# A change to a kernel

A Trainium2 kernel in raw Bass. Each change is traced through the code before it is run; then its result is given, and at the end why.

## The inputs

From the reference program:

~~~python
kernel_name = 'mk_decoder_preln_d1_seqx_r4_9a8624'
~~~

The reference program's inputs, by name, type and shape:

~~~text
x: float32 [8, 512, 256]
ctx_1024: float32 [8, 64, 256]
itok_BxS_8_8191: int32 [8, 512]
itok_BxS2_1_8191: int32 [8, 64]
mask_BxSxS2_if1: int32 [8, 512, 64]
L0_attn_Wq: float32 [256, 256]
L0_attn_Wk: float32 [256, 256]
L0_attn_Wv: float32 [256, 256]
L0_attn_Wf: float32 [256, 256]
L0_attn_g_norm_w: float32 [64]
L0_attn_Wo: float32 [256, 256]
L0_xattn_W_q: float32 [256, 256]
L0_xattn_W_k: float32 [256, 256]
L0_xattn_W_v: float32 [256, 256]
L0_xattn_W_o: float32 [256, 256]
L0_ffn_Wr: float32 [256, 8]
L0_ffn_W1: float32 [8, 256, 1024]
L0_ffn_W3: float32 [8, 256, 1024]
L0_ffn_W2: float32 [8, 1024, 256]
~~~

## The kernel

This version passes the check below. Parts that the changes do not touch are left out, as marked.

~~~python
from contextlib import ExitStack
import concourse.bass as bass
import numpy as np
from concourse import mybir
ALU = mybir.AluOpType
ACT = mybir.ActivationFunctionType
AX = mybir.AxisListType
F32 = mybir.dt.float32
I32 = mybir.dt.int32
U32 = mybir.dt.uint32
F32R = mybir.dt.float32r
BF16 = mybir.dt.bfloat16
P = 128
B, T, D = 8, 512, 256
NCH = B * T // P
CPB = T // P
KT = D // P
H, M = 4, 64
# ... lines 19 to 21 left out
XH, XD, KL = 16, 16, 64
HPT = P // XD
PAIRS = XH // 2
VW = 2 * XD + 2
XSCALE = 1.0 / 4.0
HIDDEN = 1.0e38
E, F, TOPK = 8, 1024, 2
CAP = -(-B * T * TOPK * 5 // (4 * E))
SLOTS = E * CAP
GS = 256
# ... lines 32 to 38 left out
PARTS = 3
ONES_AT = KL
PLACES_AT = KL + PARTS
# ... lines 42 to 48 left out
def decoder_layer(nc, x, qpos, kpos, mask, ctx_t, wq, wk, wv, wf, gnorm, wo,
                  xwq_t, xwk_t, xwv_t, xwo_t, wr, w1, w3, w2, out):
    key_dram = nc.dram_tensor("key_biases", (3, B * XH, KL), BF16, kind="Internal").ap()
    query_dram = nc.dram_tensor("query_places", (NCH, PARTS * PARTS, P), BF16, kind="Internal").ap()
    xe_dram = nc.dram_tensor("expert_rows", (SLOTS, ROW), F32, kind="Internal").ap()
    ctx = ExitStack()
    with ctx:
        def sb(name, shape, dt=F32):
            return ctx.enter_context(nc.sbuf_tensor(name, shape, dt))
        def sem(name):
            return ctx.enter_context(nc.semaphore(name))
        ident = sb("ident", [P, P])
        half = sb("half", [P, P])
        neg_half = sb("neg_half", [P, 4])
        idle_v, idle_g = sb("idle_v", [P, 1]), sb("idle_g", [P, 3])
        before_experts = ExitStack()
        def setup(name, shape, dt=F32):
            return before_experts.enter_context(nc.sbuf_tensor(name, shape, dt))
        slope_of, slope = setup("slope_of", [P, B, XH]), setup("slope", [P, 1])
        kp_i = setup("kp_i", [P, KL], I32)
        kp, kp_top, kb = setup("kp", [P, KL]), setup("kp_top", [P, 1]), setup("kb", [P, PARTS, KL])
        kb_part = setup("kb_part", [P, PARTS, KL], BF16)
        sl, sl_part = setup("sl", [P, PARTS, XH]), setup("sl_part", [P, PARTS, XH], BF16)
        sl_wide = setup("sl_wide", [P, PARTS, XH, KL], BF16)
        qp_i, qp = setup("qp_i", [P, NCH], I32), setup("qp", [P, NCH])
        qp_row = setup("qp_row", [P, PARTS, P])
        qp_part = setup("qp_part", [P, PARTS, P], BF16)
# ... lines 76 to 80 left out
        def part1(name, shape, dt=F32):
            return tiles1.enter_context(nc.sbuf_tensor(name, shape, dt))
        causal = part1("causal", [P, P])
        tri_half = part1("tri_half", [P, P])
        ones = part1("ones", [P, P])
        before = part1("before", [P, P], BF16)
# ... lines 87 to 89 left out
        pair_of = part1("pair_of", [P, 2])
        slopes = part1("slopes", [P, XH])
        expert_no = part1("expert_no", [P, E])
        w_in = part1("w_in", [P, KT, 4 * D])
        wo_raw = part1("wo_raw", [P, KT, D])
        gn = part1("gn", [P, 1])
        wo_s = part1("wo_s", [P, KT, D])
        xw = part1("xw", [P, 4, KT, D])
        wr_s = part1("wr_s", [P, KT, E])
        ctx_s = part1("ctx_s", [P, KT, B * KL])
        ctx2 = raw[0][:, :, :].rearrange("p k (b i n) -> p k b i n", b=B, i=2)
        key_rows = part1("key_rows", [P, XH, KL], BF16)
# ... lines 102 to 104 left out
        k_all = part1("k_all", [P, KT, B * KL])
        v_all = part1("v_all", [P, B, PAIRS, VW])
        xin = part1("xin", [P, 4, D])
        f_st, f_mv, f_var, f_rstd = (part1(t, [P, w]) for t, w in (("f_st", 6), ("f_mv", 2), ("f_var", 1), ("f_rstd", 1)))
# ... lines 109 to 151 left out
        both = part1("both", [P, E], BF16)
        taken = part1("taken", [P, E])
# ... lines 154 to 156 left out
        base = part1("base", [P, 2])
# ... lines 158 to 170 left out
        banks = ctx.enter_context(nc.psum_tensor("banks", [P, 8 * 512], F32))
        bank = [banks[:, i * 512:(i + 1) * 512] for i in range(8)]
        turns = [
# ... lines 174 to 176 left out
            [("vf", 0), ("ks_cols", 0), ("logits", 0), ("r_cols", 3)],
            [("o_cols", 1), ("values", 2), ("sums", 0)],
            [("x_scores0", 2), ("p_cols", 0)],
            [("x_scores1", 2), ("gates", 0), ("y", 1), ("e_cols1", 2), ("xq", 1)],
# ... lines 181 to 189 stand in the diff
            sem("parts_stored"), sem("sl_landed"), sem("key_rows_landed"), sem("places_landed"))
        small_made, ctx_doubled, ctx_mm, v_made = sem("small_made"), sem("ctx_doubled"), sem("ctx_mm"), sem("v_made")
        k_made = sem("k_made")
        x_landed = [sem(f"x_landed{i}") for i in range(4)]
        mask_landed = [sem(f"mask_landed{i}") for i in range(2)]
        def sems(names):
            return [sem(t) for t in names.split()]
        f_stats, f_vared, f_rstded, f_normed, f_cols_mm, f_cols_ok, qk_mm, vf_mm = sems(
# ... lines 198 to 202 left out
        logits_mm, lg_ok, lgm_ok, lgd_ok, be_ok, bsum_ok, brec_ok, bp_ok, p_mm, p_ok, mix_mm, mix_ok = sems(
            "logits_mm lg_ok lgm_ok lgd_ok be_ok bsum_ok brec_ok bp_ok p_mm p_ok mix_mm mix_ok")
# ... lines 205 to 231 left out
                def run(lag, work):
                    n = b * CPB + c - lag
                    if not isinstance(n, int) or 0 <= n < NCH:
                        work(n, (c - lag) % CPB, b + (c - lag) // CPB)
# ... lines 236 to 265 left out
        def splits(d, j, f):
            e, g = 2 * d + j // GPE, j % GPE
            if g in (1, 2, 3) and f in (3, 6) and not is_last(e, E - 1):
                return e + 1, (g - 1) * 2 + (f == 6)
            return None
        def later(n, k):
# ... lines 272 to 279 stand in the diff
        @block.sync
        def _(sp):
            def feat(w):
# ... lines 283 to 294 stand in the diff
            sp.dma_start(gn[M:2 * M, :], gcol).then_inc(w_landed, 16)
            for j, w in ((0, xwq_t), (3, xwo_t)):
                sp.dma_start(xw[:, j, :, :], feat(w)).then_inc(w_landed, 16)
            sp.dma_start(wr_s[:, :, :], feat(wr)).then_inc(w_landed, 16)
            sp.dma_start(qp_i[:, :], qpos).then_inc(w_landed, 16)
            for b in range(B):
                sp.dma_start(kp_i[b * XH:(b + 1) * XH, :], kpos[b:b + 1, :].to_broadcast([XH, KL])).then_inc(w_landed, 16)
# ... lines 302 to 313 left out
            def load_key_rows(b):
                if later(b, 1):
                    sp.wait_ge(xs_mm, b * CPB)
                sp.dma_start(key_rows[ONES_AT:ONES_AT + PARTS, :, :], key_dram[:, bass.ds(b * XH, XH), :])\
                  .then_inc(key_rows_landed, 16)
            def load_places(n):
                if later(n, 1):
# ... lines 321 to 339 stand in the diff
            def step(b, c, x_on=True):
# ... lines 341 to 351 left out
                if c == 1 and later(b, 1):
                    load_key_rows(b)
                if later(s, X2_LAG):
# ... lines 355 to 363 stand in the diff
                for c in range(CPB):
# ... lines 365 to 389 left out
        def _(pool):
            pool.memset(empty[:, :], 0.0).then_inc(consts_made, 1)
            pool.wait_ge(consts_made, 1)
            pool.iota(empty[:, D:D + 1], [[0, 1]], base=SPARE, channel_multiplier=1,
# ... lines 394 to 422 stand in the diff
            pool.affine_select(out=slope_of[:, :, :],
                               in_=slopes[:, :].rearrange("p (b h) -> p b h", b=1).to_broadcast([P, B, XH]),
                               compare_op=ALU.is_equal, fill=0.0, base=0, pattern=[[-XH, B], [-1, XH]],
# ... lines 426 to 432 stand in the diff
            pool.wait_ge(consts_step, CONSTS)
            for j in range(PARTS):
                if j == 0:
                    pool.tensor_scalar(sl[:, 0, :], slopes[:, :], -1.0, None, ALU.mult).then_inc(sl_step, 1)
                else:
                    pool.tensor_tensor(sl[:, j, :], sl[:, j - 1, :], sl_part[:, j - 1, :], ALU.subtract).then_inc(sl_step, 1)
                pool.wait_ge(sl_step, 3 * j + 1)
                pool.tensor_copy(sl_part[:, j, :], sl[:, j, :]).then_inc(sl_step, 1)
# ... lines 441 to 455 stand in the diff
                power(n, r_var, r_rstd, r_vared, r_rstded, r_normed)
            def head_power(n, c, b):
                power(n, b_ms, b_rms, ms_ok, rms_ok, bw_ok)
# ... lines 459 to 487 left out
            def send_rows(n, c, b):
# ... lines 489 to 492 left out
                hold(0)
                for k in range(2):
                    pool.indirect_dma_start(
# ... lines 496 to 503 stand in the diff
                run(1, keys)
# ... lines 505 to 511 left out
            def add_rows(g, par):
                pool.wait_ge(y_ok, g + 1)
                for a in range(2):
# ... lines 515 to 518 left out
                    pool.indirect_dma_start(
                        out=out, out_offset=bass.IndirectOffsetOnAxis(ap=token[par][a][:, :], axis=0),
                        in_=y_s[:, par, a, :], in_offset=None, compute_op=ALU.add).then_inc(added, 16)
# ... lines 522 to 524 left out
            pool.wait_ge(added, NG * 32)
# ... lines 526 to 531 stand in the diff
                act.wait_ge(ready, n + 1)
                act.activation(dst, src, ACT.Copy, scale=amount).then_inc(done, 1)
# ... lines 534 to 538 left out
                evacuate(n, x_xnt[:, :, :], two(tile["x_cols"][:, 0:D]), x_cols_mm, xq_mm, x_cols_ok)
# ... lines 540 to 543 left out
                act.activation(query_rows[0:KL, :], tile["x_cols"][0:KL, D:D + P], ACT.Copy).then_inc(query_rows_ok, 1)
# ... lines 545 to 552 left out
            def ks_columns(n, c, b):
# ... lines 554 to 557 left out
                act.activation(s_t[:, :, :], two(tile["ks_cols"][:, D:2 * D]), ACT.Copy).then_inc(ks_ok, 1)
            def e_columns(n, c, b):
# ... lines 560 to 562 left out
                for k in range(2):
# ... lines 564 to 569 stand in the diff
                act.wait_ge(vf_mm, n + 1)
# ... lines 571 to 573 left out
                act.activation(v_s[:, c % 2, :], tile["vf"][:, 0:D], ACT.Copy).then_inc(v_ok, 1)
# ... lines 575 to 616 left out
                act.activation(b_sq[:, :, :], tile["read"][:, 0:D].rearrange("p (h m) -> p h m", h=H), ACT.Square)\
# ... lines 618 to 628 left out
            def step(run):
# ... lines 630 to 635 left out
                run(0, gates)
# ... lines 637 to 642 stand in the diff
                run(3, r_columns)
# ... lines 644 to 687 left out
        def _(dve):
            dve.memset(tile["sums"], 0.0)
            for t in (*hk, *hv):
# ... lines 691 to 742 stand in the diff
                hold()
# ... lines 744 to 747 left out
                dve.tensor_scalar(var[:, :], mv[:, 1:2], EPS, None, ALU.add).then_inc(vared_s, 1)
            def norm(n, src, dst, mv, rstd, rstded_s, normed_s):
                dve.wait_ge(rstded_s, n + 1)
                dve.tensor_scalar(dst, src, mv[:, 0:1], rstd[:, 0:1], ALU.subtract, ALU.mult).then_inc(normed_s, 1)
            def wide(t, n):
                return t.rearrange("p (h a) -> p h a", a=1).to_broadcast([P, t.shape[1], n])
            def heads(t):
                return t.rearrange("p (h m) -> p h m", h=H)
# ... lines 756 to 761 stand in the diff
            def f_norm(n, c, b):
                if later(n, 1):
                    dve.wait_ge(f_cols_mm, n)
                norm(n, xin[:, c, :], f_xn[:, :], f_mv, f_rstd, f_rstded, f_normed)
# ... lines 766 to 789 left out
            def start_states(n, c, b):
                if later(n, 1):
                    dve.wait_ge(z_ok, n)
                if later(n, 2):
                    dve.wait_ge(read_mm, n - 1)
                dve.wait_ge(decay_mm, n + 1)
                if c == 0:
                    dve.memset(hk[c % 2][:, :, :], 0.0)
                    dve.memset(hv[c % 2][:, :, :], 0.0).then_inc(h_ok, 1)
                else:
                    for i in range(2):
                        own = (slice(M * i, M * i + M), slice(0, 2), slice(M * i, M * i + M))
                        dve.tensor_tensor(hk[c % 2][own], zk[own], two(decay[:, :])[own], ALU.mult)
                        last = dve.tensor_tensor(
                            hv[c % 2][own], zv[own],
                            two(tile["decay_cols"][:, 0:D])[M * i:M * i + M, :, 0:1].to_broadcast([M, 2, M]), ALU.mult)
                    last.then_inc(h_ok, 1)
# ... lines 807 to 811 left out
            def causal_scores(n, c, b):
                if later(n, 1):
                    dve.wait_ge(logits_mm, n)
                dve.wait_ge(scores_mm, n + 1)
                dve.tensor_tensor(a_s[:, :, :].rearrange("p (m i) t -> p i m t", i=2), two_banks, causal_h, ALU.mult)\
                   .then_inc(a_ok, 1)
# ... lines 818 to 820 left out
                dve.tensor_tensor(lg[:, :, :], heads(tile["logits"][:, 0:D]), heads(up[:, c % 2, :]), ALU.mult).then_inc(lg_ok, 1)
# ... lines 822 to 833 left out
            def softmax_sum(n, c, b):
                dve.wait_ge(be_ok, n + 1)
                dve.tensor_reduce(b_sum[:, :], b_e[:, :, :], AX.X, ALU.add).then_inc(bsum_ok, 1)
                dve.wait_ge(bsum_ok, n + 1)
                dve.reciprocal(b_rec[:, :], b_sum[:, :]).then_inc(brec_ok, 1)
            def causal_mix(n, c, b):
                if later(n, 1):
                    dve.wait_ge(read_mm, n)
                dve.wait_ge(mix_mm, n + 1)
                dve.tensor_tensor(bt_s[:, :, :].rearrange("p (m i) t -> p i m t", i=2), two_banks, causal_h, ALU.mult)\
                   .then_inc(mix_ok, 1)
# ... lines 845 to 864 left out
                dve.tensor_tensor(b_o[:, :, :], heads(tile["read"][:, 0:D]), wide(b_w[:, :], M), ALU.mult)\
# ... lines 866 to 887 left out
                                  tile["values"][:, 0:PAIRS * VW].rearrange("p (j n) -> p j n", n=VW)[:, :, 2 * XD:VW],
# ... lines 889 to 897 left out
                    tile["values"][:, 0:PAIRS * VW].rearrange("p (j n) -> p j n", n=VW)[:, :, 0:2 * XD]
# ... lines 899 to 905 left out
                dve.tensor_tensor(x2[:, c % 2, :], tile["xy"][:, 0:D], x1[:, c % 2, :], ALU.add).then_inc(x2_ok, 1)
# ... lines 907 to 943 left out
            def places(n, c, b):
# ... lines 945 to 963 left out
                dve.tensor_tensor(slot_f[:, :], pos[:, :], base[:, :], ALU.add).then_inc(route_step, 1)
                dve.wait_ge(route_step, n * ROUTE_STEPS + 9)
                dve.tensor_copy(r_xn[:, c % 2, 0, D + 1:ROW], r_p[:, :])
# ... lines 967 to 975 stand in the diff
                run(2, x_maximum)
# ... lines 977 to 981 left out
                run(4, places)
# ... lines 983 to 1001 stand in the diff
                hi, lo = w_s[par][m]
                dve.tensor_tensor(lo[:, i, :], raw[m][:, i, :], hi[:, i, :], ALU.subtract).then_inc(w_lo_ok, 1)
# ... lines 1004 to 1065 left out
        def _(pe):
            def flip(dst, tiles, done):
                for i, t in enumerate(tiles):
                    last = pe.transpose(dst[0:t.shape[1], i * P:(i + 1) * P], t, ident[:, :])
                last.then_inc(done, 1)
            def product(dst, pairs):
                for i, (lhs, rhs) in enumerate(pairs):
                    last = pe.matmul(dst, lhs, rhs, start=(i == 0), stop=(i == len(pairs) - 1))
# ... lines 1074 to 1106 stand in the diff
                            [(w_in[:, k, m * P:(m + 1) * P], f_xnt[:, k, :]) for k in range(KT)])
                product(tile["qk"][:, D:2 * D], [(f_xnt[:, k, :], w_in[:, k, D:2 * D]) for k in range(KT)])\
                    .then_inc(qk_mm, 1)
# ... lines 1110 to 1119 left out
            def ks_columns(n, c, b):
                pe.wait_ge(s_ok, n + 1)
                pe.wait_ge(qk_ok, n + 1)
                bank_left(pe, "ks_cols", n)
# ... lines 1124 to 1129 stand in the diff
                        i, cols = h % 2, slice(h * M, (h + 1) * M)
                        last = product(tile["sums"][M * i:M * i + M, a * D + h * M:a * D + (h + 1) * M],
                                       [(keys[:, c % 2, cols], rows[:, c % 2, cols])])
                last.then_inc(sums_mm, 1)
            def by_pair(names, keys, queries):
                for m in range(PAIRS1):
                    for i in range(2):
                        rows = slice(M * i, M * i + M)
                        last = product(tile[names[i]][:, m * P:(m + 1) * P], [(keys[rows, m, :], queries[rows, m, :])])
                return last
            def scores(n, c, b):
                pe.wait_ge(kt_ok, n + 1)
                for name in ("scores0", "scores1"):
                    bank_left(pe, name, n)
                by_pair(("scores0", "scores1"), k_t, q_t[:, c % 2, :, :]).then_inc(scores_mm, 1)
            def with_states(dst, queries, states, weights, rows, weights_ok, n):
                for m in range(PAIRS1):
# ... lines 1147 to 1149 left out
                    for h in (2 * m, 2 * m + 1):
                        cols = slice(h * M, (h + 1) * M)
                        last = pe.matmul(dst[:, cols], weights[:, h, :], rows[:, cols], start=False, stop=(h % 2 == 1))
                return last
            def logits(n, c, b):
                pe.wait_ge(h_ok, n + 1)
                bank_left(pe, "logits", n)
                last = with_states(tile["logits"], q_t[:, c % 2, :, :], hk[c % 2], a_s, s_s[:, c % 2, :], a_ok, n)
# ... lines 1158 to 1163 stand in the diff
                pe.wait_ge(p_ok, n + 1)
                for name in ("mix0", "mix1"):
                    bank_left(pe, name, n)
                by_pair(("mix0", "mix1"), s_t, p_t).then_inc(mix_mm, 1)
            def read_out(n, c, b):
                pe.wait_ge(p_ok, n + 1)
                bank_left(pe, "read", n)
                last = with_states(tile["read"], p_t, hv[c % 2], bt_s, v_s[:, c % 2, :], mix_ok, n)
                last.then_inc(read_mm, 1)
            def o_columns(n, c, b):
                pe.wait_ge(bo_ok, n + 1)
                bank_left(pe, "o_cols", n)
# ... lines 1176 to 1186 stand in the diff
                pe.wait_ge(x_cols_ok, n + 1)
                bank_left(pe, "xq", n)
                for m in range(2):
                    last = product(tile["xq"][:, m * P:(m + 1) * P],
                                   [(xw[:, 0, k, m * P:(m + 1) * P], x_xnt[:, k, :]) for k in range(KT)])
                last.then_inc(xq_mm, 1)
# ... lines 1193 to 1225 left out
                    last = product(tile["values"][:, j * VW:(j + 1) * VW], [(e_t[:, j, :], v_bd[:, j, :])])
# ... lines 1227 to 1234 left out
                product(tile["xy"][:, 0:D], [(xo_t[:, k, :], xw[:, 3, k, :]) for k in range(KT)]).then_inc(xy_mm, 1)
# ... lines 1236 to 1239 left out
            def r_logits(n, c, b):
                pe.wait_ge(r_cols_ok, n + 1)
                bank_left(pe, "r_logits", n)
                product(tile["r_logits"][:, 0:E], [(r_xnt[:, k, :], wr_s[:, k, :]) for k in range(KT)]).then_inc(rlg_mm, 1)
            def counts(n, c, b):
                pe.wait_ge(both_ok, n + 1)
# ... lines 1246 to 1258 stand in the diff
                run(3, x_project_o)
# ... lines 1260 to 1268 stand in the diff
                run(0, p_columns)
# ... lines 1270 to 1276 stand in the diff
                if later(g, 1):
                    pe.wait_ge(xet_ok, g)
                flip(bank[0], [xe[:, par, a, k * P:(k + 1) * P] for k in range(KT) for a in range(2)], xet_mm)
# ... lines 1280 to 1339 left out
~~~

## The check

Each version is built for the chip and then run in the instruction-level simulator with its race detector on. The run must end, and the outputs must be finite and agree with the reference within bounds. A version can fail by a data race, a semaphore race, a deadlock, NaN or inf, wrong values, a read of memory that it has not written, or a refusal by the build. The simulator fills memory that was never written with NaN and refuses most reads of bytes that still belong to an earlier tile. The race detector takes semaphore waits and drains, with what follows from them, as order. Queue order serves between TensorE's matmuls and transposes, except in the row-tile case below; on another engine it does not order a compute instruction's write after an earlier compute instruction's read, whatever the distance. It also counts as data races, when nothing orders them, two engines on one PSUM bank and 32-partition quadrant, reads included; two matmuls from different row tiles of one tiling mode into one bank and quadrant; and two Pool instructions in which different Q7 cores both read or both write the same 16 partitions, the cores being counted from each operand's start partition. A wait on an engine's compute instruction covers its earlier compute instructions. Most reads of SBUF or PSUM bytes last written under another tensor's name are refused, padding included.

## Change 1, to the kernel above

~~~diff
--- before.py
+++ after.py
@@ -181,9 +181,12 @@
             [("r_logits", 4), ("xy", 3), ("x_cols", 1)],
         ]
         tile = {t: bank[i][:, :] for i, turn in enumerate(turns) for t, _ in turn}
+        KEYS_AT = ("x_cols", "read")
+        VALUES_AT = ("values", "p_cols", "x_cols", "read")
         x_scores_all = banks[:, 5 * 512:7 * 512].rearrange("p (h k) -> p h k", h=XH)
         two_banks = banks[:, 512:3 * 512].rearrange("p (i c) -> p i c", i=2)[:, :, 0:D].rearrange("p i (m t) -> p i m t", m=2)
         consts_made, w_landed, ctx_landed, zeros_sent = sem("consts_made"), sem("w_landed"), sem("ctx_landed"), sem("zeros_sent")
+        vf_landed, qk_landed, chunk_consts = sem("vf_landed"), sem("qk_landed"), sem("chunk_consts")
         consts_step = sem("consts_step")
         kb_step, sl_step, qp_step, qp_mm = sem("kb_step"), sem("sl_step"), sem("qp_step"), sem("qp_mm")
         parts_stored, sl_landed, key_rows_landed, places_landed = (
@@ -272,8 +275,9 @@
             return not isinstance(n, int) or n >= k
         def is_last(n, last):
             return isinstance(n, int) and n == last
-        CONSTS = 20 + XH
-        W_LOADS = 11 + B
+        CONSTS = 11 + XH
+        W_LOADS = 7 + B
+        CHUNK_CONSTS = 9
         x_rows = x.rearrange("b (c p) d -> (b c p) d", p=P)
         mask_rows = mask.rearrange("b t k -> (b t) k")
         block = ctx.enter_context(nc.Block())
@@ -283,12 +287,12 @@
                 return w.rearrange("(k p) n -> p k n", p=P)
             def load_x(n, c):
                 sp.dma_start(xin[:, c, :], x_rows[bass.ds(n * P, P), :]).then_inc(x_landed[c], 16)
+            load_x(0, 0)
+            for j, w, landed in ((2, wv, vf_landed), (3, wf, vf_landed), (0, wq, qk_landed), (1, wk, qk_landed)):
+                sp.dma_start(w_in[:, :, j * D:(j + 1) * D], feat(w)).then_inc(landed, 16)
             sp.dma_start(ctx_s[:, :, :], feat(ctx_t)).then_inc(ctx_landed, 16)
             for j, w in ((1, xwk_t), (2, xwv_t)):
                 sp.dma_start(xw[:, j, :, :], feat(w)).then_inc(ctx_landed, 16)
-            load_x(0, 0)
-            for j, w in enumerate((wq, wk, wv, wf)):
-                sp.dma_start(w_in[:, :, j * D:(j + 1) * D], feat(w)).then_inc(w_landed, 16)
             sp.dma_start(wo_raw[:, :, :], feat(wo)).then_inc(w_landed, 16)
             gcol = gnorm.rearrange("(m a) -> m a", a=1)
             sp.dma_start(gn[0:M, :], gcol).then_inc(w_landed, 16)
@@ -321,19 +325,20 @@
                     sp.wait_ge(xs_mm, n)
                 sp.dma_start(query_rows[PLACES_AT:BIAS_ROWS, :], query_dram[bass.ds(n, 1), :, :].rearrange("a r t -> (a r) t"))\
                   .then_inc(places_landed, 16)
-            sp.wait_ge(consts_step, CONSTS)
-            for j in range(PARTS):
-                sp.wait_ge(sl_step, 3 * j + 3)
-                rows = slice(PLACES_AT + j * PARTS, PLACES_AT + (j + 1) * PARTS)
-                sp.dma_start(key_rows[rows, :, :], sl_wide[0:PARTS, j, :, :]).then_inc(sl_landed, 16)
-            sp.wait_ge(kb_step, 9)
-            sp.dma_start(key_dram.rearrange("i p k -> p i k"), kb_part[:, :, :]).then_inc(parts_stored, 16)
-            sp.wait_ge(qp_step, 7)
-            for j in range(PARTS):
-                sp.dma_start(query_dram[:, j * PARTS:(j + 1) * PARTS, :], qp_part[0:NCH, :, :]).then_inc(parts_stored, 16)
-            sp.wait_ge(parts_stored, 64)
-            load_key_rows(0)
-            load_places(0)
+            def key_biases():
+                sp.wait_ge(consts_step, CONSTS)
+                for j in range(PARTS):
+                    sp.wait_ge(sl_step, 3 * j + 3)
+                    rows = slice(PLACES_AT + j * PARTS, PLACES_AT + (j + 1) * PARTS)
+                    sp.dma_start(key_rows[rows, :, :], sl_wide[0:PARTS, j, :, :]).then_inc(sl_landed, 16)
+                sp.wait_ge(kb_step, 9)
+                sp.dma_start(key_dram.rearrange("i p k -> p i k"), kb_part[:, :, :]).then_inc(parts_stored, 16)
+                sp.wait_ge(qp_step, 7)
+                for j in range(PARTS):
+                    sp.dma_start(query_dram[:, j * PARTS:(j + 1) * PARTS, :], qp_part[0:NCH, :, :]).then_inc(parts_stored, 16)
+                sp.wait_ge(parts_stored, 64)
+                load_key_rows(0)
+                load_places(0)
             def store_x2(n, par):
                 sp.wait_ge(x2_ok, n + 1)
                 sp.dma_start(out[bass.ds(n * P, P), :], x2[:, par, :]).then_inc(x2_stored[par], 16)
@@ -355,9 +360,11 @@
                     store_x2(s - X2_LAG, (c - X2_LAG) % 2)
             for c in range(2 * CPB):
                 step(c // CPB, c % CPB)
+                if c == 0:
+                    key_biases()
                 if c < 4:
                     empty_rows(c)
-            sp.wait_ge(ctx_mm, 1 + B)
+            sp.wait_ge(ctx_mm, 1 + B // 2)
             sp.wait_ge(sl_landed, 16 * PARTS)
             load_expert(0)
             with sp.Fori(2, B - 1) as b:
@@ -394,29 +401,41 @@
                       allow_small_or_imprecise_dtypes=True).then_inc(consts_made, 1)
             pool.iota(token_no[:, :], [[P, NCH]], base=0, channel_multiplier=1,
                       allow_small_or_imprecise_dtypes=True).then_inc(consts_made, 1)
-            pool.memset(ident[:, :], 0.0).then_inc(consts_step, 1)
-            pool.memset(ones[:, :], 1.0).then_inc(consts_step, 1)
+            def hold(i):
+                return pool.tensor_tensor(idle_g[:, i:i + 1], half[:, 0:1], half[:, 0:1], ALU.add)
+            def power(n, var, rstd, ready, done, used):
+                if later(n, 1):
+                    pool.wait_ge(used, n)
+                pool.wait_ge(ready, n + 1)
+                pool.tensor_tensor(rstd[:, :], var[:, :], neg_half[:, 0:var.shape[1]], ALU.pow).then_inc(done, 1)
+            def f_power(n, c, b):
+                power(n, f_var, f_rstd, f_vared, f_rstded, f_normed)
+            pool.memset(ident[:, :], 0.0).then_inc(chunk_consts, 1)
+            pool.memset(ones[:, :], 1.0).then_inc(chunk_consts, 1)
+            pool.memset(half[:, :], 0.5).then_inc(chunk_consts, 1)
+            pool.memset(neg_half[:, :], -0.5).then_inc(chunk_consts, 1)
+            pool.memset(taken[:, :], 0.0).then_inc(chunk_consts, 1)
+            pool.iota(expert_no[:, :], [[1, E]], base=0, channel_multiplier=0,
+                      allow_small_or_imprecise_dtypes=True).then_inc(chunk_consts, 1)
+            pool.wait_ge(chunk_consts, 3)
+            pool.affine_select(out=ident[:, :], in_=ident[:, :], compare_op=ALU.not_equal, fill=1.0,
+                               base=0, pattern=[[-1, P]], channel_multiplier=1).then_inc(chunk_consts, 1)
+            pool.affine_select(out=tri_half[:, :], in_=half[:, :], compare_op=ALU.is_ge, fill=-0.5,
+                               base=0, pattern=[[1, P]], channel_multiplier=-1).then_inc(chunk_consts, 1)
+            pool.affine_select(out=causal[:, :], in_=ones[:, :], compare_op=ALU.is_ge, fill=0.0,
+                               base=0, pattern=[[1, P]], channel_multiplier=-1).then_inc(chunk_consts, 1)
+            pool.wait_ge(chunk_consts, CHUNK_CONSTS)
+            f_power(0, 0, 0)
             pool.memset(all_b[:, :], 1.0).then_inc(consts_step, 1)
-            pool.memset(half[:, :], 0.5).then_inc(consts_step, 1)
-            pool.memset(neg_half[:, :], -0.5).then_inc(consts_step, 1)
-            pool.memset(taken[:, :], 0.0).then_inc(consts_step, 1)
             for h in range(XH):
                 pool.memset(slopes[:, h:h + 1], SLOPE[h]).then_inc(consts_step, 1)
-            pool.iota(expert_no[:, :], [[1, E]], base=0, channel_multiplier=0,
-                      allow_small_or_imprecise_dtypes=True).then_inc(consts_step, 1)
-            pool.wait_ge(consts_step, 7 + XH)
-            pool.affine_select(out=ident[:, :], in_=ident[:, :], compare_op=ALU.not_equal, fill=1.0,
-                               base=0, pattern=[[-1, P]], channel_multiplier=1).then_inc(consts_step, 1)
-            pool.affine_select(out=causal[:, :], in_=ones[:, :], compare_op=ALU.is_ge, fill=0.0,
-                               base=0, pattern=[[1, P]], channel_multiplier=-1).then_inc(consts_step, 1)
-            pool.affine_select(out=tri_half[:, :], in_=half[:, :], compare_op=ALU.is_ge, fill=-0.5,
-                               base=0, pattern=[[1, P]], channel_multiplier=-1).then_inc(consts_step, 1)
+            pool.wait_ge(consts_step, 1 + XH)
             pool.affine_select(out=before[:, :], in_=all_b[:, :], compare_op=ALU.is_gt, fill=0.0,
                                base=0, pattern=[[1, P]], channel_multiplier=-1).then_inc(consts_step, 1)
             for tile, n, w in ((diag16, HPT, XD), (pair_of, 2, KL)):
                 pool.affine_select(out=tile[:, :], in_=ones[:, 0:n], compare_op=ALU.is_ge, fill=0.0,
                                    base=0, pattern=[[-w, n]], channel_multiplier=1).then_inc(consts_step, 1)
-            pool.wait_ge(consts_step, 13 + XH)
+            pool.wait_ge(consts_step, 4 + XH)
             for tile, n, w in ((diag16, HPT, XD), (pair_of, 2, KL)):
                 pool.affine_select(out=tile[:, :], in_=tile[:, :], compare_op=ALU.is_ge, fill=0.0,
                                    base=w - 1, pattern=[[w, n]], channel_multiplier=-1).then_inc(consts_step, 1)
@@ -426,7 +445,7 @@
                                channel_multiplier=1).then_inc(consts_step, 1)
             pool.memset(key_rows[:, :, :], 0.0).then_inc(consts_step, 1)
             pool.memset(query_rows[:, :], 1.0).then_inc(consts_step, 1)
-            pool.wait_ge(consts_step, 18 + XH)
+            pool.wait_ge(consts_step, 9 + XH)
             pool.affine_select(out=key_rows[0:KL, :, :], in_=key_rows[0:KL, :, :], compare_op=ALU.not_equal, fill=1.0,
                                base=0, pattern=[[0, XH], [-1, KL]], channel_multiplier=1).then_inc(consts_step, 1)
             pool.tensor_tensor(diag4[:, :], diag16[:, 0:HPT // 2], diag16[:, HPT // 2:HPT], ALU.add).then_inc(consts_step, 1)
@@ -441,15 +460,6 @@
                 pool.wait_ge(sl_step, 3 * j + 2)
                 pool.tensor_copy(sl_wide[:, j, :, :], sl_part[:, j, :].rearrange("p (h a) -> p h a", a=1)
                                  .to_broadcast([P, XH, KL])).then_inc(sl_step, 1)
-            def hold(i):
-                return pool.tensor_tensor(idle_g[:, i:i + 1], half[:, 0:1], half[:, 0:1], ALU.add)
-            def power(n, var, rstd, ready, done, used):
-                if later(n, 1):
-                    pool.wait_ge(used, n)
-                pool.wait_ge(ready, n + 1)
-                pool.tensor_tensor(rstd[:, :], var[:, :], neg_half[:, 0:var.shape[1]], ALU.pow).then_inc(done, 1)
-            def f_power(n, c, b):
-                power(n, f_var, f_rstd, f_vared, f_rstded, f_normed)
             def x_power(n, c, b):
                 power(n, x_var, x_rstd, x_vared, x_rstded, x_normed)
             def r_power(n, c, b):
@@ -496,8 +506,11 @@
                         out=xe_dram, out_offset=bass.IndirectOffsetOnAxis(ap=send[:, par, k:k + 1], axis=0),
                         in_=r_xn[:, par, k, :], in_offset=None, bounds_check=SLOTS - 1, oob_is_err=False)\
                         .then_inc(sent[2 * par + k], 16)
+            def f_power_later(n, c, b):
+                if later(n, 1):
+                    f_power(n, c, b)
             def step(run):
-                run(0, f_power)
+                run(0, f_power_later)
                 run(2, values)
                 run(1, head_power)
                 run(4, send_rows)
@@ -526,6 +539,7 @@
         @block.scalar
         def _(act):
             act.preload_act_table_set("natural_log_exp_and_others")
+            act.wait_ge(chunk_consts, CHUNK_CONSTS)
             def evacuate(n, dst, src, ready, used, done, amount=1.0):
                 if later(n, 1):
                     act.wait_ge(used, n)
@@ -564,6 +578,12 @@
                     last = act.activation(e_t[:, 4 * k:4 * k + 4, :],
                                           tile[f"e_cols{k}"].rearrange("p (k t) -> p k t", k=4), ACT.Copy)
                 last.then_inc(et_ok, 1)
+            def context_keys(n, c, b):
+                if not later(n, 1):
+                    act.wait_ge(ctx_mm, 1)
+                    for k in range(KT):
+                        last = act.activation(k_all[:, k, :], tile[KEYS_AT[k]], ACT.Copy)
+                    last.then_inc(k_made, 1)
             def p_columns(n, c, b):
                 evacuate(n, p_t[:, :, :], two(tile["p_cols"][:, 0:D]), p_mm, read_mm, p_ok)
             def f_absolute(n, c, b):
@@ -637,6 +657,7 @@
                 run(1, o_columns)
                 run(2, x_exp)
                 run(0, ks_columns)
+                run(0, context_keys)
                 run(2, e_columns)
                 run(1, x_columns)
                 run(0, softmax_exp)
@@ -691,52 +712,6 @@
                 dve.memset(t[:, :, :], 0.0).then_inc(halves_zeroed, 1)
             def hold():
                 dve.memset(idle_v[:, :], 0.0)
-            dve.wait_ge(ctx_landed, 48)
-            for k in range(KT):
-                dve.tensor_copy(ctx2[:, k, :, :, :],
-                                ctx_s[:, k, :].rearrange("p (b a k) -> p b a k", b=B, a=1).to_broadcast([P, B, 2, KL]))\
-                   .then_inc(ctx_doubled, 1)
-            dve.wait_ge(consts_step, CONSTS)
-            dve.wait_ge(ctx_mm, 1)
-            for k in range(KT):
-                last = dve.tensor_copy(k_all[:, k, :], bank[k][:, :])
-            last.then_inc(k_made, 1)
-            for b in range(B):
-                dve.wait_ge(ctx_mm, 2 + b)
-                dve.tensor_tensor(
-                    v_all[:, b, :, 0:2 * XD].rearrange("p j (i d) -> p j i d", i=2),
-                    bank[2 + b % 6][:, 0:D].rearrange("p (j i d) -> p j i d", j=PAIRS, i=2),
-                    pair_of[:, :].rearrange("p (a i b) -> p a i b", a=1, b=1).to_broadcast([P, PAIRS, 2, XD]),
-                    ALU.mult).then_inc(v_made, 1)
-                dve.tensor_copy(v_all[:, b, :, 2 * XD:VW],
-                                pair_of[:, :].rearrange("p (a i) -> p a i", a=1).to_broadcast([P, PAIRS, 2]))\
-                   .then_inc(v_made, 1)
-            dve.wait_ge(w_landed, W_LOADS * 16)
-            for k in range(KT):
-                dve.tensor_scalar(wo_s[:, k, :], wo_raw[:, k, :], gn[:, 0:1], None, ALU.mult).then_inc(small_made, 1)
-            dve.tensor_copy(qp[:, :], qp_i[:, :]).then_inc(qp_step, 1)
-            dve.tensor_reduce(slope[:, :], slope_of[:, :, :].rearrange("p b h -> p (b h)"), AX.X, ALU.add).then_inc(kb_step, 1)
-            dve.tensor_copy(kp[:, :], kp_i[:, :]).then_inc(kb_step, 1)
-            dve.wait_ge(kb_step, 2)
-            dve.tensor_reduce(kp_top[:, :], kp[:, :], AX.X, ALU.max).then_inc(kb_step, 1)
-            dve.wait_ge(kb_step, 3)
-            hold()
-            dve.tensor_scalar(kb[:, 0, :], kp[:, :], kp_top[:, 0:1], slope[:, 0:1], ALU.subtract, ALU.mult).then_inc(kb_step, 1)
-            for i in range(PARTS):
-                dve.wait_ge(kb_step, 4 + 2 * i)
-                dve.tensor_copy(kb_part[:, i, :], kb[:, i, :]).then_inc(kb_step, 1)
-                if i < 2:
-                    dve.wait_ge(kb_step, 5 + 2 * i)
-                    dve.tensor_tensor(kb[:, i + 1, :], kb[:, i, :], kb_part[:, i, :], ALU.subtract).then_inc(kb_step, 1)
-            dve.wait_ge(qp_mm, 1)
-            dve.tensor_copy(qp_row[0:NCH, 0, :], bank[2][0:NCH, 0:P]).then_inc(qp_step, 1)
-            for i in range(PARTS):
-                dve.wait_ge(qp_step, 2 + 2 * i)
-                dve.tensor_copy(qp_part[0:NCH, i, :], qp_row[0:NCH, i, :]).then_inc(qp_step, 1)
-                if i < 2:
-                    dve.wait_ge(qp_step, 3 + 2 * i)
-                    dve.tensor_tensor(qp_row[0:NCH, i + 1, :], qp_row[0:NCH, i, :], qp_part[0:NCH, i, :], ALU.subtract)\
-                       .then_inc(qp_step, 1)
             def statistics(n, src, st, mv, var, step_s, vared_s, rstded_s):
                 dve.bn_stats(st[:, :], src).then_inc(step_s, 1)
                 dve.wait_ge(step_s, 2 * n + 1)
@@ -756,6 +731,51 @@
             def two(t):
                 return t.rearrange("p (k t) -> p k t", k=2)
             causal_h = causal[:, :].rearrange("p (a b t) -> p a b t", a=1, b=1).to_broadcast([P, 2, 2, P])
+            def double_context():
+                dve.wait_ge(ctx_landed, 48)
+                for k in range(KT):
+                    dve.tensor_copy(ctx2[:, k, :, :, :],
+                                    ctx_s[:, k, :].rearrange("p (b a k) -> p b a k", b=B, a=1).to_broadcast([P, B, 2, KL]))\
+                       .then_inc(ctx_doubled, 1)
+                dve.wait_ge(consts_step, CONSTS)
+            def context_values(part):
+                for b in range(part * B // 4, (part + 1) * B // 4):
+                    dve.wait_ge(ctx_mm, 2 + b // 2)
+                    dve.tensor_tensor(
+                        v_all[:, b, :, 0:2 * XD].rearrange("p j (i d) -> p j i d", i=2),
+                        tile[VALUES_AT[b // 2]][:, b % 2 * D:(b % 2 + 1) * D].rearrange("p (j i d) -> p j i d", j=PAIRS, i=2),
+                        pair_of[:, :].rearrange("p (a i b) -> p a i b", a=1, b=1).to_broadcast([P, PAIRS, 2, XD]),
+                        ALU.mult).then_inc(v_made, 1)
+                    dve.tensor_copy(v_all[:, b, :, 2 * XD:VW],
+                                    pair_of[:, :].rearrange("p (a i) -> p a i", a=1).to_broadcast([P, PAIRS, 2]))\
+                       .then_inc(v_made, 1)
+            def small_tables():
+                dve.wait_ge(w_landed, W_LOADS * 16)
+                for k in range(KT):
+                    dve.tensor_scalar(wo_s[:, k, :], wo_raw[:, k, :], gn[:, 0:1], None, ALU.mult).then_inc(small_made, 1)
+                dve.tensor_copy(qp[:, :], qp_i[:, :]).then_inc(qp_step, 1)
+                dve.tensor_reduce(slope[:, :], slope_of[:, :, :].rearrange("p b h -> p (b h)"), AX.X, ALU.add).then_inc(kb_step, 1)
+                dve.tensor_copy(kp[:, :], kp_i[:, :]).then_inc(kb_step, 1)
+                dve.wait_ge(kb_step, 2)
+                dve.tensor_reduce(kp_top[:, :], kp[:, :], AX.X, ALU.max).then_inc(kb_step, 1)
+                dve.wait_ge(kb_step, 3)
+                hold()
+                dve.tensor_scalar(kb[:, 0, :], kp[:, :], kp_top[:, 0:1], slope[:, 0:1], ALU.subtract, ALU.mult).then_inc(kb_step, 1)
+                for i in range(PARTS):
+                    dve.wait_ge(kb_step, 4 + 2 * i)
+                    dve.tensor_copy(kb_part[:, i, :], kb[:, i, :]).then_inc(kb_step, 1)
+                    if i < 2:
+                        dve.wait_ge(kb_step, 5 + 2 * i)
+                        dve.tensor_tensor(kb[:, i + 1, :], kb[:, i, :], kb_part[:, i, :], ALU.subtract).then_inc(kb_step, 1)
+                dve.wait_ge(qp_mm, 1)
+                dve.tensor_copy(qp_row[0:NCH, 0, :], tile["xy"][0:NCH, 0:P]).then_inc(qp_step, 1)
+                for i in range(PARTS):
+                    dve.wait_ge(qp_step, 2 + 2 * i)
+                    dve.tensor_copy(qp_part[0:NCH, i, :], qp_row[0:NCH, i, :]).then_inc(qp_step, 1)
+                    if i < 2:
+                        dve.wait_ge(qp_step, 3 + 2 * i)
+                        dve.tensor_tensor(qp_row[0:NCH, i + 1, :], qp_row[0:NCH, i, :], qp_part[0:NCH, i, :], ALU.subtract)\
+                           .then_inc(qp_step, 1)
             def f_statistics(n, c, b):
                 dve.wait_ge(x_landed[c], (n - c) * 4 + 16)
                 statistics(n, xin[:, c, :], f_st, f_mv, f_var, f_stats, f_vared, f_rstded)
@@ -967,9 +987,30 @@
                 dve.tensor_tensor(r_xn[:, c % 2, 1, D + 1:ROW], r_p[:, :], r_e[:, :], ALU.mult)
                 dve.wait_ge(route_step, n * ROUTE_STEPS + ROUTE_STEPS)
                 dve.tensor_tensor(send[:, c % 2, :], slot_f[:, :], off_f[:, :], ALU.add).then_inc(slots_ok, 1)
+            def f_norm_and_context(n, c, b):
+                f_norm(n, c, b)
+                if not later(n, 1):
+                    double_context()
+            def states_and_values(n, c, b):
+                if not later(n, 1):
+                    context_values(0)
+                start_states(n, c, b)
+            def sum_and_values(n, c, b):
+                softmax_sum(n, c, b)
+                if not later(n, 1):
+                    for part in (2, 3):
+                        context_values(part)
+            def scores_and_context(n, c, b):
+                causal_scores(n, c, b)
+                if not later(n, 1):
+                    context_values(1)
+            def mix_and_tables(n, c, b):
+                causal_mix(n, c, b)
+                if not later(n, 1):
+                    small_tables()
             def step(run):
                 run(0, f_statistics)
-                run(0, f_norm)
+                run(0, f_norm_and_context)
                 run(1, end_states)
                 run(1, head_squares)
                 run(1, head_squares2)
@@ -983,19 +1024,19 @@
                 run(0, queries_keys)
                 run(0, slot_values)
                 run(3, residual2)
-                run(0, start_states)
+                run(0, states_and_values)
                 run(3, r_statistics)
                 run(1, residual1)
                 run(1, x_statistics)
-                run(0, causal_scores)
+                run(0, scores_and_context)
                 run(1, x_norm)
                 run(3, r_norm)
                 run(0, slot_logits)
                 run(0, gate_probs)
-                run(0, softmax_sum)
+                run(0, sum_and_values)
                 run(2, x_denominators)
                 run(2, x_outputs)
-                run(0, causal_mix)
+                run(0, mix_and_tables)
             def split_weights(e, par, piece):
                 m, i = piece // 2, piece % 2
                 dve.wait_ge(w_hi_ok, e * PIECES + piece + 1)
@@ -1074,33 +1115,37 @@
                 return last
             def halves(t):
                 return [t[:, k * P:(k + 1) * P] for k in range(2)]
-            pe.wait_ge(ctx_landed, 48)
-            for m in range(KT):
-                last = product(bank[m][:, :], [(xw[:, 1, k, m * P:(m + 1) * P], ctx_s[:, k, :]) for k in range(KT)])
-            last.then_inc(ctx_mm, 1)
-            pe.wait_ge(ctx_doubled, KT)
-            for b in range(B):
-                if b >= 6:
-                    pe.wait_ge(v_made, 2 * (b - 5))
-                product(bank[2 + b % 6][:, 0:D], [
-                    (ctx2[:, k, b, :, :].rearrange("p a k -> p (a k)"), xw[:, 2, k, :]) for k in range(KT)]).then_inc(ctx_mm, 1)
-            pe.wait_ge(consts_step, CONSTS)
-            pe.wait_ge(w_landed, W_LOADS * 16)
-            pe.wait_ge(qp_step, 1)
-            pe.transpose(bank[2][0:NCH, 0:P], qp[:, :], ident[:, :]).then_inc(qp_mm, 1)
-            pe.wait_ge(qp_step, 2)
-            pe.wait_ge(small_made, 2)
-            pe.wait_ge(k_made, 1)
-            pe.wait_ge(v_made, 2 * B)
+            def context_keys():
+                pe.wait_ge(ctx_landed, 48)
+                for m in range(KT):
+                    last = product(tile[KEYS_AT[m]],
+                                   [(xw[:, 1, k, m * P:(m + 1) * P], ctx_s[:, k, :]) for k in range(KT)])
+                last.then_inc(ctx_mm, 1)
+                pe.wait_ge(ctx_doubled, KT)
+            def context_values(part):
+                for b in range(part * B // 4, (part + 1) * B // 4):
+                    last = product(tile[VALUES_AT[b // 2]][:, b % 2 * D:(b % 2 + 1) * D], [
+                        (ctx2[:, k, b, :, :].rearrange("p a k -> p (a k)"), xw[:, 2, k, :]) for k in range(KT)])
+                last.then_inc(ctx_mm, 1)
+            def query_positions():
+                pe.wait_ge(w_landed, W_LOADS * 16)
+                pe.wait_ge(qp_step, 1)
+                pe.wait_ge(v_made, 2 * B)
+                pe.transpose(tile["xy"][0:NCH, 0:P], qp[:, :], ident[:, :]).then_inc(qp_mm, 1)
+            pe.wait_ge(chunk_consts, CHUNK_CONSTS)
             def f_columns(n, c, b):
                 pe.wait_ge(f_normed, n + 1)
                 bank_left(pe, "f_cols", n)
                 flip(tile["f_cols"], halves(f_xn), f_cols_mm)
             def project_vf(n, c, b):
                 pe.wait_ge(f_cols_ok, n + 1)
+                if not later(n, 1):
+                    pe.wait_ge(vf_landed, 32)
                 bank_left(pe, "vf", n)
                 product(tile["vf"], [(f_xnt[:, k, :], w_in[:, k, 2 * D:4 * D]) for k in range(KT)]).then_inc(vf_mm, 1)
             def project_qk(n, c, b):
+                if not later(n, 1):
+                    pe.wait_ge(qk_landed, 32)
                 bank_left(pe, "qk", n)
                 for m in range(2):
                     product(tile["qk"][:, m * P:(m + 1) * P],
@@ -1124,6 +1169,8 @@
                 flip(tile["ks_cols"], halves(k_s[:, c % 2, :]) + halves(s_s[:, c % 2, :]), ks_mm)
             def sum_states(n, c, b):
                 pe.wait_ge(v_ok, n + 1)
+                if not later(n, 1):
+                    pe.wait_ge(v_made, 2 * B // 4)
                 bank_left(pe, "sums", n)
                 for a, (keys, rows) in enumerate(((k_s, s_s), (s_s, v_s))):
                     for h in range(H):
@@ -1158,6 +1205,8 @@
                 last.then_inc(logits_mm, 1)
             def p_columns(n, c, b):
                 pe.wait_ge(bp_ok, n + 1)
+                if not later(n, 1):
+                    pe.wait_ge(v_made, 2 * B // 2)
                 bank_left(pe, "p_cols", n)
                 flip(tile["p_cols"], halves(b_p), p_mm)
             def mix(n, c, b):
@@ -1176,11 +1225,15 @@
                 flip(tile["o_cols"], halves(b_o[:, :, :].rearrange("p h m -> p (h m)")), o_mm)
             def project_o(n, c, b):
                 pe.wait_ge(o_ok, n + 1)
+                if not later(n, 1):
+                    pe.wait_ge(small_made, 2)
                 bank_left(pe, "y", n)
                 product(tile["y"][:, 0:D], [(o_t[:, k, :], wo_s[:, k, :]) for k in range(2)]).then_inc(y_mm, 1)
             def x_columns(n, c, b):
                 pe.wait_ge(x_normed, n + 1)
                 pe.wait_ge(hid_ok, n + 1)
+                if not later(n, 1):
+                    pe.wait_ge(qp_step, 2)
                 bank_left(pe, "x_cols", n)
                 flip(tile["x_cols"], halves(x_xn) + [hid[:, :]], x_cols_mm)
             def x_queries(n, c, b):
@@ -1246,13 +1299,34 @@
                 bank_left(pe, "counts", n)
                 product(tile["counts"][:, 0:E], [(before[:, :], both[:, :])])
                 product(tile["counts"][:, E:2 * E], [(all_b[:, :], both[:, :])]).then_inc(cnt_mm, 1)
+            def project_qk_and_context(n, c, b):
+                project_qk(n, c, b)
+                if not later(n, 1):
+                    context_keys()
+                    context_values(0)
+            def scores_and_values(n, c, b):
+                scores(n, c, b)
+                if not later(n, 1):
+                    context_values(1)
+            def logits_and_values(n, c, b):
+                logits(n, c, b)
+                if not later(n, 1):
+                    pe.wait_ge(k_made, 1)
+                    context_values(2)
+                    context_values(3)
+            def read_and_positions(n, c, b):
+                if not later(n, 1):
+                    pe.wait_ge(v_made, 2 * B)
+                read_out(n, c, b)
+                if not later(n, 1):
+                    query_positions()
             def step(run):
                 run(2, x_scores)
                 run(0, f_columns)
                 run(4, r_logits)
                 run(3, xo_columns)
                 run(0, project_vf)
-                run(0, project_qk)
+                run(0, project_qk_and_context)
                 run(1, o_columns)
                 run(4, counts)
                 run(0, sum_gates)
@@ -1260,9 +1334,9 @@
                 run(0, decay_columns)
                 run(0, ks_columns)
                 run(1, project_o)
-                run(0, scores)
+                run(0, scores_and_values)
                 run(2, e_columns)
-                run(0, logits)
+                run(0, logits_and_values)
                 run(1, x_columns)
                 run(2, values)
                 run(3, r_columns)
@@ -1270,7 +1344,7 @@
                 run(1, x_queries)
                 run(0, mix)
                 run(0, sum_states)
-                run(0, read_out)
+                run(0, read_and_positions)
             over_chunks(pe, step)
             def columns(g, par):
                 pe.wait_ge(xe_landed[par], (g - par) * 8 + 16)
~~~

### Trace

1. The hunks, in order.
 - Names: `KEYS_AT`, `VALUES_AT`; semaphores `vf_landed`, `qk_landed`, `chunk_consts`.
 - Constants: `CONSTS` 20+XH to 11+XH, `W_LOADS` 11+B to 7+B, `CHUNK_CONSTS = 9`.
 - SP: x(0) and `w_in` are loaded first; `key_biases()` runs after `step(0, 0)`; the guard before `load_expert(0)` becomes `ctx_mm >= 1 + B // 2`.
 - Pool: nine constants move to `chunk_consts`; `f_power(0, 0, 0)` is issued early and skipped in the steps.
 - ACT: a new wait, and `context_keys`, which writes `k_all` in chunk 0.
 - DVE: the preamble becomes functions hooked into chunk 0.
 - PE: context products and the qp transpose move into chunk 0, on banks of `x_cols`, `read`, `values`, `p_cols`, `xy`.

2. Do the counts match? `chunk_consts`: ident, ones, half, neg_half, taken, expert_no make 6, and three selects make 9. The inner wait of 3 covers ident, ones and half, which are the selects' inputs. `consts_step`: all_b 1, slopes to 1+XH, `before` and two selects to 4+XH, two more to 6+XH, `slope_of` 7+XH, two memsets 9+XH, the key_rows select and diag4 11+XH. Each printed wait agrees. `w_landed`: wo_raw, two gn, xw 0 and 3, wr_s, qp_i make 7, plus B for kp_i. vf and qk take 32 each, which is the full count of two DMAs.

3. Can the early `f_power` hang Pool? It waits for `f_vared >= 1`. DVE reaches `f_statistics(0)` after its memsets, and needs `x_landed[0] >= 16`, whose load is now first among the SP loads printed. Pool answers with `f_rstded`, DVE runs `f_norm`, then `double_context` waits for CONSTS, which Pool produces after `f_power` with no printed need of DVE. `neg_half` is covered by the wait of 9. No cycle arises.

4. Chunk 0 on PE, against the others. `f_columns`, vf (waits `vf_landed`), qk, then keys (`ctx_mm` 1), then `ctx_doubled >= 2`, which DVE gave before entering the rest of its step. Values part 0 covers b=0,1 and raises `ctx_mm` to 2. After scores, part 1 gives 3. After logits PE waits `k_made >= 1`, then parts 2 and 3 give 4 and 5. DVE waits `2 + b // 2`: 2, 3, 4, 5 for the four pairs. Its hooks stand at start_states (2), after causal_scores (3), after softmax_sum (4, 5).
 Does each side wait only on earlier work? `scores` precedes part 1 on PE, and `causal_scores` signals `a_ok` before DVE waits for 3, so logits can proceed. ACT's `context_keys` follows `ks_columns`, whose PE product precedes scores. `softmax_sum` waits on ACT after that point. PE finishes parts 2 and 3 before `p_columns`, so DVE's waits for 4 and 5 never need `bp_ok`. The printed order is acyclic.

5. The end of chunk 0. PE waits `v_made >= 16` before `read_out`; DVE has made 8 pairs, thus 16, before `causal_mix`. `mix_ok` precedes `small_tables`, so `read_out` can run. `small_tables` raises `qp_step` to 1 and later waits for `qp_mm`; PE in `query_positions` waits `qp_step >= 1`, `w_landed` and `v_made`, all met. Then `qp_step` reaches 7 and SP leaves `key_biases`. SP stands there through chunk 0: is x(1) needed meanwhile? DVE finishes chunk 0 with x(0) alone. Lines 341 to 351 of SP's step are left out, so whether they wait on anything `key_biases` provides cannot be read.

6. Banks. Bank 3 begins with vf, by counting back from `x_scores_all` at 5 and 6; 4 has o_cols, values, sums; 5 has x_scores0, p_cols; 7 has r_logits, xy, x_cols.
 - Bank 4: DVE's `memset(tile["sums"])` precedes `f_normed`, which PE awaited. Part 0 fills 512 columns; `sum_states` waits `v_made >= 4`, exactly b=0,1. Off-diagonal blocks hold finite products, but `hk[own]` and `hv[own]` take only own blocks.
 - Bank 5: `p_columns` waits `v_made >= 8`, the end of part 1. x_scores0 has lag 2, so it is absent.
 - Bank 7: keys, then part 2 after `k_made`, then the transpose after `v_made >= 16`, then `x_columns(0)` after `qp_step >= 2`. Lags 3 and 4 keep xy and r_logits away until later steps.

7. The bank of `read`. Keys for m=1 go there after qk, and part 3 after `k_made`. Between the write and ACT's copy PE can issue part 0, gates, decay_columns, ks_columns, scores, part 1 and logits; between part 3 and DVE's reads it issues p_columns, mix, sum_states. ks_cols and logits are on 3, p_cols and part 1 on 5, sums and part 0 on 4, gates on 6. scores and mix are read through `two_banks`, banks 1 and 2. If `read` is on bank 0 these do not touch it, but f_cols, qk or decay_cols may share it; lines 174 to 176 are left out. f_cols would be harmless, since `project_vf` waits `f_cols_ok`. A shared qk or decay_cols would be a conflict. This stays open.

8. Two groups in one bank: each `product` opens with start=True and ends before the next begins. The Trainium skill's PSUM page says a start clears bits over the whole bank, not data; the finished half keeps its data and the second half's k=1 adds on its own bits. Sound.

9. `k_all` was DVE's and is now ACT's. Who orders Pool's `keys` (lag 1) after it? Pool's step 1 starts with `f_power_later(1)`, awaiting `f_vared >= 2`. DVE gives that after chunk 0's `softmax_sum`, which awaited `be_ok` from ACT, and `context_keys` precedes `softmax_exp` there. The order follows. PE has `k_made` itself. `v_all` is DVE's, before the same signal.

10. Waits that went with the removed blocks. PE's preamble `w_landed` wait returns in `query_positions`, before x_queries, x_project_o and r_logits. `small_made >= 2` returns in `project_o(0)`, step 1. PE's CONSTS wait is gone: `before` and `all_b` serve counts at lag 4, following DVE's CONSTS wait through its signals. ACT's write of `query_rows` follows `x_cols_mm`, behind `x_normed` from DVE, hence behind Pool's memset. `causal` is read by DVE after CONSTS.

11. Reuse of `raw[0]` as ctx2: `load_expert(0)` waits `ctx_mm >= 5`, and the total is 1 + 4 = 5. All readers are done. The setup buffers that DVE fills still come after every value product, and SP has passed `key_biases` by then, so any sharing with expert tiles keeps its order.

12. Operand rules: ACT and DVE read PSUM fp32 into SBUF, with one PSUM input each; the transpose writes 32 partitions of fp32. ACT's Copy of 512 columns is one bank. Legal. Hooks test `not later(n, 1)`, true only for the integer 0, so no loop body repeats them.

13. Weighing: no fault is found in the printed lines. The riskiest new access is the key product and part 3 in the bank of `read`; the line `pe.wait_ge(k_made, 1)` and the wait `v_made, 2 * B` before `read_out` close it against `read` itself, while the unseen turns leave a residue, which would show as a PSUM race or wrong values. The forecast is a pass.

Verdict before the run: it passes the check (chance of passing: 77 in 100).

### Result

The version passed the check. It also gave the right result on a Trainium2 chip.

## Why change 1 passed

A near version failed with a data race:

~~~text
PsumBankConflict: PSUM bank conflict (core 0): DVE READ(banks) and the earlier PE WRITE(banks) both use PSUM bank 5, partitions 0-31, and nothing orders them: the earlier instruction is PE instruction #50 and engine DVE is only synchronized with PE instructions through #40.
Prior Instruction I-8085 :  PE Matmult out=[dt.float32@banks_set+2688:[[4096, 128], [1, 128]]] in=[dt.float32@ident_set:[[128, 128], [1, 128]], dt.float32@b_p_set+128:[[256, 128], [1, 128]]] start_tensor_calc=True stop_tensor_calc=True is_transpose=True tile_size=(128, 128) tile_position=(0, 0)  update:S[p_mm]++1
[cut]
~~~

From that version to this one:

~~~diff
--- before.py
+++ after.py
@@ -365,5 +365,5 @@
                 if c < 4:
                     empty_rows(c)
-            sp.wait_ge(ctx_mm, 1 + B)
+            sp.wait_ge(ctx_mm, 1 + B // 2)
             sp.wait_ge(sl_landed, 16 * PARTS)
             load_expert(0)
@@ -999,6 +999,10 @@
                 softmax_sum(n, c, b)
                 if not later(n, 1):
-                    for part in (1, 2, 3):
+                    for part in (2, 3):
                         context_values(part)
+            def scores_and_context(n, c, b):
+                causal_scores(n, c, b)
+                if not later(n, 1):
+                    context_values(1)
             def mix_and_tables(n, c, b):
                 causal_mix(n, c, b)
@@ -1025,5 +1029,5 @@
                 run(1, residual1)
                 run(1, x_statistics)
-                run(0, causal_scores)
+                run(0, scores_and_context)
                 run(1, x_norm)
                 run(3, r_norm)
@@ -1166,4 +1170,6 @@
             def sum_states(n, c, b):
                 pe.wait_ge(v_ok, n + 1)
+                if not later(n, 1):
+                    pe.wait_ge(v_made, 2 * B // 4)
                 bank_left(pe, "sums", n)
                 for a, (keys, rows) in enumerate(((k_s, s_s), (s_s, v_s))):
@@ -1200,4 +1206,6 @@
             def p_columns(n, c, b):
                 pe.wait_ge(bp_ok, n + 1)
+                if not later(n, 1):
+                    pe.wait_ge(v_made, 2 * B // 2)
                 bank_left(pe, "p_cols", n)
                 flip(tile["p_cols"], halves(b_p), p_mm)
~~~

The easiest place to break is a bank lent to two users in chunk 0. `VALUES_AT` puts context products in the bank of `p_cols`: PE writes part 1 (b=2,3) there, DVE reads it, then PE reuses the bank for the transpose of `b_p`. `pe.wait_ge(bp_ok, n + 1)` says nothing about DVE's reads of those products when DVE makes them after `softmax_sum`.

The near version shows this. Its DVE read part 1 only after `softmax_sum`, in `for part in (1, 2, 3)`, and its `p_columns` had no `v_made` wait. The message names bank 5 and a PE transpose of `b_p` at offset 2688, which is 5 * 512 + 128, the second half of `p_cols`; the DVE reader is likely part 1 of `context_values`.

The passing version waits for `v_made >= 2 * B // 2`, that is 8: two increments for each of b=0 to 3, so every part 1 read is done. DVE now reads part 1 in `scores_and_context`, before `softmax_sum`, so the count is met early.

The deciding rule is in the message and the Trainium skill's PSUM page: two engines on one bank and 32-partition quadrant need an order, reads included. In the kernel before the change, all these products preceded chunk 0, and PE waited `v_made, 2 * B`.

The trace in hindsight. The forecast was right. Step 6 decided it: it put `p_cols` on bank 5 and closed it with `v_made >= 8`, "the end of part 1", exactly what the near version lacked. Step 7's doubt about banks sharing with `read`, and step 5's about SP's unseen lines, rested on left-out code; the pass shows no conflict or hang there in the simulator, and the chip run gave the right result. Step 6's statement that only own blocks of the sums are taken rests partly on `end_states`, which is not printed.

To carry over. When setup products are moved into a running chunk and borrow PSUM banks from its tiles, check that the next writer of each bank waits on the semaphore of the borrowed data's reader, or on a later compute instruction of that engine, with a count that covers every read from that bank.
